# A change to a kernel

A Trainium2 kernel in raw Bass. Each change is traced through the code before it is run; then its result is given, and at the end why.

## The inputs

From the reference program:

~~~python
kernel_name = 'mk_gnn_resnorm_d1_gnn_r8_3ff2d0'
~~~

The reference program's inputs, by name, type and shape:

~~~text
x: float32 [6250, 128]
src: int32 [106250]
dst: int32 [106250]
edge_attr_5: float32 [106250, 5]
L0_gnn_Wm1: float32 [128, 5]
L0_gnn_bm1: float32 [128]
L0_gnn_Wm2: float32 [128, 128]
L0_gnn_bm2: float32 [128]
L0_gnn_Wm3: float32 [128, 128]
L0_gnn_bm3: float32 [128]
L0_gnn_ln_g: float32 [256]
L0_gnn_ln_b: float32 [256]
L0_gnn_Wu1: float32 [214, 256]
L0_gnn_bu1: float32 [214]
L0_gnn_Wu2: float32 [172, 214]
L0_gnn_bu2: float32 [172]
L0_gnn_Wu3: float32 [128, 172]
L0_gnn_bu3: float32 [128]
~~~

## The kernel

This version passes the check below. Parts that the changes do not touch are left out, as marked.

~~~python
import concourse.bass as bass
from concourse import mybir
from contextlib import ExitStack
import numpy as np
F32 = mybir.dt.float32
F32R = mybir.dt.float32r
BF16 = mybir.dt.bfloat16
I32 = mybir.dt.int32
ALU = mybir.AluOpType
ACT = mybir.ActivationFunctionType
AX = mybir.AxisListType
NODES, EDGES, D, DE = 6250, 106250, 128, 5
U1, U2 = 214, 172
P = 128
GT = 4
GE = GT * P
PIECE = 8192
PIECES = -(-EDGES // PIECE)
EPAD = PIECES * PIECE
GROUPS = EPAD // GE
TILES = EPAD // P
R = DE + 1
K54 = 9 * R
PC = R * PIECE // P
CHUNK = 2048
CG = CHUNK // GE
BODY = 2 * CG
TURNS = GROUPS // BODY
PG = PIECE // GE
W = D + 1
WH = D + 2
WL = WH + D
WIN = 64
NT = -(-NODES // P)
LASTROWS = NODES - (NT - 1) * P
ST = 4
SUPERS = -(-NT // ST)
H1, H2 = U1 // 2, U2 // 2
NB = 7
SLOPE = 0.01
EPS = 1e-5
def gnn_kernel(nc, ea, dst_t, dst_g, x, wm1, wm1t, bm1, wm2t, bm2, wm3t, bm3, ln_g, ln_b,
               wu1t, bu1, wu2t, bu2, wu3t, bu3, out):
    ctx = ExitStack()
    with ctx:
        def sb(name, shape, dt=F32):
            return ctx.enter_context(nc.sbuf_tensor(name, shape, dt))
        def sem(name):
            return ctx.enter_context(nc.semaphore(name))
        parts_dram = nc.dram_tensor("parts_dram", [PIECES, K54, PIECE], BF16)
        wparts_dram = nc.dram_tensor("wparts_dram", [3 * R, 2 * D], BF16)
        meta_dram = nc.dram_tensor("meta_dram", [3, GROUPS], I32)
        ps = ctx.enter_context(nc.psum_tensor("ps", [P, 8, 512], F32))
# ... lines 54 to 67 left out
        wu1 = sb("wu1", [P, 2, U1])
        wu2 = sb("wu2", [H1, 2, U2])
        wu3 = sb("wu3", [H2, 2, D])
        bu1c = sb("bu1c", [H1, 2])
        bu2c = sb("bu2c", [H2, 2])
        bu3b = sb("bu3b", [P, D])
        half = sb("half", [P, ST])
        eps = sb("eps", [P, ST])
        minus = sb("minus", [P, ST])
        ea_sb = sb("ea_sb", [P, PC])
        zero_pc = sb("zero_pc", [P, PC])
        ea_part = sb("ea_part", [P, 3, PC], BF16)
        gmin = sb("gmin", [GROUPS // 2, 2], I32)
        gmax = sb("gmax", [GROUPS // 2, 2], I32)
        gpar = sb("gpar", [GROUPS // 2, 2], I32)
        ghalf = sb("ghalf", [GROUPS // 2, 2], I32)
        gmeta = sb("gmeta", [GROUPS // 2, 3, 2], I32)
        base_b = sb("base_b", [P, GROUPS], I32)
        slot_row = sb("slot_row", [1, GROUPS], I32)
        span_row = sb("span_row", [1, GROUPS], I32)
# ... lines 88 to 95 left out
        onehot = sb("onehot", [P, 2, GE], F32R)
        acc = sb("acc", [P, 2, NT, W])
        shift = sb("shift", [P, NT, W])
        x_sb = sb("x_sb", [P, NT, D])
        xb = sb("xb", [P, 2, ST, D])
        agg = sb("agg", [P, 2, ST, W])
        aggT = sb("aggT", [P, ST * P])
        msg = sb("msg", [P, 2, ST, D])
        bn = sb("bn", [P, ST, 12])
        mv = sb("mv", [P, 2, ST, 2])
        rstd = sb("rstd", [P, 2, ST])
        mrs = sb("mrs", [P, 2, ST])
        nrm = sb("nrm", [P, 2, ST, 2 * D])
        nrmT = sb("nrmT", [P, 2, ST * P])
        z1, u1 = (shared[0:H1, n, :, :] for n in range(2))
        z2, u2 = (shared[0:H2, n, :, :] for n in range(2, 4))
        y = sb("y", [P, 2, ST, D])
        ybn = sb("ybn", [P, ST, 6])
        ymv = sb("ymv", [P, 2, ST, 2])
        yrstd = sb("yrstd", [P, 2, ST])
        ymrs = sb("ymrs", [P, 2, ST])
        o_sb = sb("o_sb", [P, 2, ST, D])
        gdst = shift[0:GROUPS // 2, :, :].rearrange("p a b -> p (a b)")[:, 0:2 * GE].bitcast(I32)\
            .rearrange("p (a e) -> p a e", a=2)
        node_iota = shift[:, :, :].rearrange("p a b -> p (a b)")[:, 0:NT * P]
        weights_in = sem("weights_in")
        late_in = sem("late_in")
# ... lines 123 to 125 left out
        ea_in = sem("ea_in")
        dst_in = sem("dst_in")
        consts = sem("consts")
# ... lines 129 to 132 left out
        split_step = sem("split_step")
        parts_ready = sem("parts_ready")
        parts_out = sem("parts_out")
# ... lines 136 to 142 left out
        acc_zero = sem("acc_zero")
# ... lines 144 to 167 left out
        edges_done = sem("edges_done")
        shift_in = [sem(f"shift_in{n}") for n in range(2)]
        agg_ready = sem("agg_ready")
        a1_done = sem("a1_done")
        aggT_ready = sem("aggT_ready")
        a2_done = sem("a2_done")
        msg_ready = sem("msg_ready")
        bn_ready = sem("bn_ready")
        stats_ready = sem("stats_ready")
        rstd_step = sem("rstd_step")
        nrm_ready = sem("nrm_ready")
        xb_ready = sem("xb_ready")
        t_done = sem("t_done")
        nrmT_ready = sem("nrmT_ready")
        u1_done = sem("u1_done")
        z1_ready = sem("z1_ready")
        u1_ready = sem("u1_ready")
        u2_done = sem("u2_done")
        z2_ready = sem("z2_ready")
        u2_ready = sem("u2_ready")
        u3_done = sem("u3_done")
        y_ready = sem("y_ready")
        ybn_ready = sem("ybn_ready")
        ystats_ready = sem("ystats_ready")
        yrstd_step = sem("yrstd_step")
        rstd_ready = sem("rstd_ready")
        yrstd_ready = sem("yrstd_ready")
        out_ready = sem("out_ready")
        out_stored = [sem(f"out_stored{n}") for n in range(2)]
        N_WEIGHTS, N_LATE = 5, 14
        def node_steps(eng, step, first, last):
            lo, hi = 3, 9
            for s in range(first, lo):
                step(s, s % 2, lambda q, s=s: 0 <= s + q < SUPERS, s)
            with eng.Fori(0, (hi - lo) // 2) as i:
                for j in range(2):
                    step(2 * i + lo + j, (lo + j) % 2, lambda q: True, None)
            for s in range(hi, last + 1):
                step(s, s % 2, lambda q, s=s: 0 <= s + q < SUPERS, s)
        def tiles_of(s, q, static):
            return ST if static is None or static + q < SUPERS - 1 else NT - ST * (SUPERS - 1)
        def from_tile(s, q):
            return (s + q) * ST
        block = ctx.enter_context(nc.Block())
        @block.sync
        def _(sp):
            sp.dma_start(ea_sb[:, :], ea[0]).then_inc(ea_in, 16)
            sp.dma_start(gdst[:, :, :], dst_g.rearrange("p (a e) -> p a e", a=2)).then_inc(dst_in, 16)
            sp.dma_start(dst_sb[:, :], dst_t).then_inc(dst_in, 16)
            def store_parts(q):
                sp.wait_ge(parts_ready, q + 1)
                for p in range(3):
                    rows = parts_dram[bass.ds(q, 1), 3 * R * p:3 * R * (p + 1), :]
                    sp.dma_start(rows.rearrange("q (rep r) n -> (q rep) (r n)", rep=3)
                                 .rearrange("rep (x c) -> x rep c", x=P),
                                 ea_part[:, p, :].unsqueeze(1).to_broadcast([P, 3, PC])).then_inc(parts_out, 16)
            def load_piece(q):
                sp.dma_start(ea_sb[:, :], ea[bass.ds(q, 1), :, :].rearrange("q p c -> (q p) c")).then_inc(ea_in, 16)
            sp.wait_ge(meta_step, 6)
            for kind in range(3):
# ... lines 228 to 234 left out
            def load_late():
                for dst, src in [
                    (w3t[:, :], wm3t), (bm3b[:, :], bm3.partition_broadcast(P)),
                    (wu1[:, :, :], wu1t.rearrange("(a p) m -> p a m", p=P)),
                    (wu2[:, :, :], wu2t.rearrange("(a p) m -> p a m", p=H1)),
                    (wu3[:, :, :], wu3t.rearrange("(a p) m -> p a m", p=H2)),
                    (bu3b[:, :], bu3.partition_broadcast(P)),
                ]:
                    sp.dma_start(dst, src).then_inc(late_in, 16)
                for dst, src, rows in [(lng, ln_g, P), (lnb, ln_b, P), (bu1c, bu1, H1), (bu2c, bu2, H2)]:
                    sp.dma_start(dst[:, :], src.rearrange("(a p) -> p a", p=rows),
                                 allow_slow_non_contiguous=True).then_inc(late_in, 16)
                for n in range(3):
                    a, b = n * (NT // 3), (n + 1) * (NT // 3)
                    sp.dma_start(x_sb[:, a:b, :], x[a * P:b * P, :].rearrange("(t p) f -> p t f", p=P)).then_inc(late_in, 16)
                sp.wait_ge(x_zero, 1)
                sp.dma_start(x_sb[0:LASTROWS, NT - 1, :], x[(NT - 1) * P:NODES, :]).then_inc(late_in, 16)
            sp.wait_ge(flag_ready, 1)
            general = sp.value_load(flag[0:1, 0:1], min_val=0, max_val=1)
            with sp.If(general < 1):
                def load_chunk(q, k, free):
                    if free:
                        sp.wait_ge(s2_done, q * PG + CG * (k - 1))
                    sp.dma_start(a54[:, k % 2, :], parts_dram[bass.ds(q, 1), :, k * CHUNK:(k + 1) * CHUNK]
                                 .rearrange("q r n -> (q r) n")).then_inc(chunk_in[k % 2], 16)
                def feed(q, first, store, load):
                    sp.wait_ge(parts_out, 48 * (q + 1))
                    load_chunk(q, 0, not first)
                    load_chunk(q, 1, not first)
                    if store:
                        store_parts(q + 1)
                    if load:
                        load_piece(q + 2)
                    load_chunk(q, 2, True)
                    load_chunk(q, 3, True)
                feed(0, True, True, True)
                load_late()
                with sp.Fori(1, PIECES - 2) as q:
                    feed(q, False, True, True)
                feed(PIECES - 2, False, True, False)
                feed(PIECES - 1, False, False, False)
            with sp.Else():
                load_late()
# ... lines 278 to 280 left out
                store_parts(PIECES - 1)
                sp.wait_ge(parts_out, 48 * PIECES)
                with sp.Fori(0, PIECES) as q:
                    with sp.Fori(0, PIECE // P) as k:
# ... lines 285 to 288 left out
            for n, (a, b) in enumerate([(0, 2 * ST), (2 * ST, NT)]):
                lo = max(a, 1)
                sp.dma_start(shift[0:WIN, lo:b, :], acc[WIN:P, 1, lo - 1:b - 1, :]).then_inc(shift_in[n], 16)
                sp.dma_start(shift[WIN:P, a:b, :], acc[0:WIN, 1, a:b, :]).then_inc(shift_in[n], 16)
            for s in range(SUPERS):
                t0 = s * ST * P
# ... lines 295 to 298 left out
                else:
                    sp.dma_start(out[t0:NODES, :], o_sb[0:LASTROWS, s % 2, 0, :]).then_inc(out_stored[s % 2], 16)
            sp.wait_ge(out_stored[0], 16 * ((SUPERS + 1) // 2))
            sp.wait_ge(out_stored[1], 16 * (SUPERS // 2))
        @block.scalar
        def _(act):
# ... lines 305 to 320 left out
                def first_relu(g, j, peeled):
                    act.wait_ge(s1_done, g + 1)
                    if not (peeled and g < 2):
                        act.wait_ge(s2_done, g - 1)
                    act.activation(h1[:, j % 2, :], ps[:, j % 2, :], ACT.Relu, scale=1.0 - SLOPE).then_inc(h1_ready, 1)
                def second_relu(g, j, peeled):
                    act.wait_ge(s2_done, g + 1)
                    if not (peeled and g < 2):
                        act.wait_ge(h2_ready, g - 1)
                    act.activation(relu2[:, j % 2, :], ps[:, 2 + j % 2, :], ACT.Relu, scale=1.0 - SLOPE)\
                        .then_inc(relu2_ready, 1)
                def high_part(g, j, peeled):
                    act.wait_ge(h2_ready, g + 1)
                    if not (peeled and g < 4):
                        act.wait_ge(s3_done, g - 3)
                    act.activation(h2_parts[:, j % 4, :, 0:D], h2[:, j % 2, :].rearrange("p (t f) -> p t f", t=GT),
                                   ACT.Copy).then_inc(hi_ready, 1)
                def act_edge_step(s, j, peeled):
                    first_relu(s, j, peeled)
                    if not (peeled and s < 2):
                        high_part(s - 2, (j - 2) % BODY, peeled)
                    if not (peeled and s < 1):
                        second_relu(s - 1, (j - 1) % BODY, peeled)
# ... lines 344 to 360 left out
            def copy_aggT(s, q, static):
                nt = tiles_of(s, q, static)
                act.wait_ge(a1_done, s + q + 1)
                if static is None or static + q >= 1:
                    act.wait_ge(a2_done, s + q)
                act.activation(aggT[:, 0:nt * P], ps[:, 0, 0:nt * P], ACT.Copy).then_inc(aggT_ready, 1)
            def scale_nrmT(s, static):
                n = tiles_of(s, 0, static) * P
                if static is None or static >= 1:
                    act.wait_ge(u1_done, 2 * s)
                for h in range(2):
                    act.wait_ge(t_done, 2 * s + h + 1)
                    act.activation(nrmT[:, h, 0:n], ps[:, 1 + h, 0:n], ACT.Identity,
                                   bias=lnb[:, h:h + 1], scale=lng[:, h:h + 1]).then_inc(nrmT_ready, 1)
            def add_bias(s, static, done, read, z, bank, bias, rows, ready):
                n = tiles_of(s, 0, static) * P
                for h in range(2):
                    act.wait_ge(done, 2 * s + h + 1)
                    if static is None or static >= 1:
                        act.wait_ge(read, 2 * s + h - 1)
                    act.activation(z[:, h, 0:n], ps[0:rows, bank + h, 0:n], ACT.Identity, bias=bias[:, h:h + 1])\
                        .then_inc(ready, 1)
            def normalise(s, q, par, static, half_):
                nt = tiles_of(s, q, static)
                t0 = from_tile(s, q)
                b = (par + q) % 2
                if half_ == 0:
                    act.wait_ge(rstd_ready, s + q + 1)
                    if static is None or static + q >= 2:
                        act.wait_ge(t_done, 2 * (s + q - 1))
                for t in range(nt):
                    src = msg[:, b, t, :] if half_ else x_sb[:, bass.ds(t0 + t, 1), :].rearrange("p a f -> p (a f)")
                    last = act.activation(nrm[:, b, t, half_ * D:(half_ + 1) * D], src, ACT.Identity,
                                          bias=mrs[:, b, t:t + 1], scale=rstd[:, b, t:t + 1])
                last.then_inc(nrm_ready, 1)
            def finish(s, q, par, static):
                nt = tiles_of(s, q, static)
                b = 1 - par
                act.wait_ge(yrstd_ready, s + q + 1)
                if static is None:
                    act.wait_ge(out_stored[b], (s + q - b) * 8)
                elif static + q >= 2:
                    act.wait_ge(out_stored[b], 16 * ((static + q - b) // 2))
                for t in range(nt):
                    last = act.activation(o_sb[:, b, t, :], y[:, b, t, :], ACT.Identity,
                                          bias=ymrs[:, b, t:t + 1], scale=yrstd[:, b, t:t + 1])
                last.then_inc(out_ready, 1)
            def act_step(s, par, has, static):
                if has(0):
                    scale_nrmT(s, static)
                if has(2):
                    copy_aggT(s, 2, static)
                if has(1):
                    normalise(s, 1, par, static, 0)
                if has(0):
                    add_bias(s, static, u1_done, u1_ready, z1, 3, bu1c, H1, z1_ready)
                if has(1):
                    normalise(s, 1, par, static, 1)
                if has(-1):
                    finish(s, -1, par, static)
                if has(0):
                    add_bias(s, static, u2_done, u2_ready, z2, 5, bu2c, H2, z2_ready)
            node_steps(act, act_step, -2, SUPERS)
        @block.gpsimd
        def _(pool):
            pool.memset(b2row[:, :], 0.0).then_inc(b2row_zero, 1)
            pool.iota(iota[:, :], pattern=[[1, P]], base=0, channel_multiplier=0,
                      allow_small_or_imprecise_dtypes=True).then_inc(consts, 1)
            pool.memset(zero_pc[:, :], 0.0).then_inc(split_step, 1)
            def split_piece(q, first):
                pool.wait_ge(ea_in, 16 * (q + 1))
                pool.wait_ge(split_step, 3 * q + 1)
                if not first:
                    pool.wait_ge(parts_out, 48 * q)
                pool.tensor_tensor(ea_part[:, 0, :], ea_sb[:, :], zero_pc[:, :], ALU.add).then_inc(split_step, 1)
                pool.wait_ge(split_step, 3 * q + 2)
                pool.tensor_tensor(ea_sb[:, :], ea_sb[:, :], ea_part[:, 0, :], ALU.subtract).then_inc(split_step, 1)
                pool.wait_ge(split_step, 3 * q + 3)
                pool.tensor_tensor(ea_part[:, 1, :], ea_sb[:, :], zero_pc[:, :], ALU.add).then_inc(split_step, 1)
                pool.wait_ge(split_step, 3 * q + 4)
                pool.tensor_tensor(ea_part[:, 2, :], ea_sb[:, :], ea_part[:, 1, :], ALU.subtract).then_inc(parts_ready, 1)
            split_piece(0, True)
            pool.memset(h2_parts[:, :, :, D:D + 1].bitcast(F32), 1.0).then_inc(ones_ready, 1)
            pool.memset(h2_parts[:, :, :, D + 1:WH].bitcast(F32), 0.0).then_inc(ones_ready, 1)
            pool.memset(x_sb[:, NT - 1, :], 0.0).then_inc(x_zero, 1)
            pool.memset(half[:, :], -0.5).then_inc(consts, 1)
            pool.memset(eps[:, :], EPS).then_inc(consts, 1)
            pool.memset(minus[:, :], -1.0).then_inc(consts, 1)
            pool.memset(ident[:, :], 0.0).then_inc(pool_ident, 1)
            pool.wait_ge(pool_ident, 1)
            pool.affine_select(out=ident[:, :], in_=ident[:, :], compare_op=ALU.not_equal, fill=1.0,
                               base=0, pattern=[[-1, P]], channel_multiplier=1).then_inc(pool_ident, 1)
            pool.wait_ge(flag_ready, 1)
            general = pool.value_load(flag[0:1, 0:1], min_val=0, max_val=1)
            with pool.If(general < 1):
                def low_part(g, j):
                    pool.wait_ge(hi_ready, g + 1)
                    pool.tensor_tensor(h2_parts[:, j % 4, :, WH:WL], h2[:, j % 2, :].rearrange("p (t f) -> p t f", t=GT),
                                       h2_parts[:, j % 4, :, 0:D].bitcast(F32), ALU.subtract).then_inc(lo_ready, 1)
                def piece_turn(q, split):
                    if split:
                        split_piece(q + 1, False)
                    for j in range(PG):
                        low_part(q * PG + j, j)
                piece_turn(0, True)
                with pool.Fori(1, PIECES - 1) as q:
                    piece_turn(q, True)
                piece_turn(PIECES - 1, False)
            with pool.Else():
                pool.iota(node_iota, pattern=[[1, NT * P]], base=0, channel_multiplier=0,
                          allow_small_or_imprecise_dtypes=True).then_inc(g_iota, 1)
                with pool.Fori(1, PIECES) as q:
                    split_piece(q, False)
                with pool.Fori(0, TILES) as t:
                    pool.wait_ge(g_hi_ready, t + 1)
                    pool.tensor_tensor(h2_parts[:, 0, 0, WH:WL], h2[:, 0, 0:P], h2_parts[:, 0, 0, 0:D].bitcast(F32),
                                       ALU.subtract).then_inc(g_lo_ready, 1)
            pool.wait_ge(consts, 4)
            pool.wait_ge(late_in, 16 * N_LATE)
            def add_bu3(s, par, static):
                nt = tiles_of(s, 0, static)
                if static is None or static >= 2:
                    pool.wait_ge(y_ready, s - 1)
                pool.tensor_tensor(xb[:, par, 0:nt, :], x_sb[:, bass.ds(from_tile(s, 0), nt), :],
                                   bu3b[:, :].unsqueeze(1).to_broadcast([P, nt, D]), ALU.add).then_inc(xb_ready, 1)
            def scales(n, nt, b, ready, step, used, used_per, used_from, mv_, r, m, done):
                pool.wait_ge(ready, n + 1)
                if used_from:
                    pool.wait_ge(used, (n - 1) * used_per)
                pool.tensor_tensor(r[:, b, 0:nt], mv_[:, b, 0:nt, 1], eps[:, 0:nt], ALU.add).then_inc(step, 1)
                pool.wait_ge(step, 3 * n + 1)
                pool.tensor_tensor(r[:, b, 0:nt], r[:, b, 0:nt], half[:, 0:nt], ALU.pow).then_inc(step, 1)
                pool.wait_ge(step, 3 * n + 2)
                pool.tensor_tensor(m[:, b, 0:nt], mv_[:, b, 0:nt, 0], r[:, b, 0:nt], ALU.mult).then_inc(step, 1)
                pool.wait_ge(step, 3 * n + 3)
                pool.tensor_tensor(m[:, b, 0:nt], m[:, b, 0:nt], minus[:, 0:nt], ALU.mult).then_inc(done, 1)
            def pool_step(s, par, has, static):
                if has(0):
                    add_bu3(s, par, static)
                if has(-1):
                    scales(s - 1, tiles_of(s, -1, static), 1 - par, ystats_ready, yrstd_step, out_ready, 1,
                           static is None or static >= 3, ymv, yrstd, ymrs, yrstd_ready)
                if has(2):
                    scales(s + 2, tiles_of(s, 2, static), par, stats_ready, rstd_step, nrm_ready, 2,
                           static is None or static >= 0, mv, rstd, mrs, rstd_ready)
            node_steps(pool, pool_step, -2, SUPERS)
        @block.vector
        def _(dve):
            dve.wait_ge(dst_in, 32)
            dve.tensor_reduce(gmin[:, :], gdst[:, :, :], AX.X, ALU.min).then_inc(meta_step, 1)
            dve.tensor_reduce(gmax[:, :], gdst[:, :, :], AX.X, ALU.max).then_inc(meta_step, 1)
            dve.wait_ge(meta_step, 2)
            dve.tensor_scalar(gmeta[:, 0, :], gmin[:, :], -WIN, None, ALU.bitwise_and).then_inc(meta_step, 1)
            dve.tensor_scalar(gpar[:, :], gmin[:, :], 6, 1, ALU.logical_shift_right, ALU.bitwise_and)
            dve.tensor_scalar(ghalf[:, :], gmin[:, :], 7, None, ALU.logical_shift_right).then_inc(meta_step, 1)
            dve.wait_ge(meta_step, 4)
            dve.tensor_tensor(gmeta[:, 2, :], gmax[:, :], gmeta[:, 0, :], ALU.subtract).then_inc(meta_step, 1)
            dve.scalar_tensor_tensor(out=gmeta[:, 1, :], in0=gpar[:, :], scalar=float(NT), in1=ghalf[:, :],
                                     op0=ALU.mult, op1=ALU.add).then_inc(meta_step, 1)
            dve.wait_ge(lin_mm, 1)
            dve.wait_ge(b2row_in, 16)
            dve.scalar_tensor_tensor(out=wres[:, 1, :], in0=ps[0:R, 7, 0:D], scalar=SLOPE, in1=b2row[:, :],
                                     op0=ALU.mult, op1=ALU.add)
            dve.tensor_copy(wres[:, 0, :], w1t[:, :]).then_inc(wsplit, 1)
            dve.wait_ge(wsplit, 1)
            for part in range(3):
                dve.tensor_copy(wpart[:, part, :, :], wres[:, :, :]).then_inc(wsplit, 1)
                if part < 2:
                    dve.wait_ge(wsplit, 2 + 2 * part)
                    dve.tensor_tensor(wres[:, :, :], wres[:, :, :], wpart[:, part, :, :], ALU.subtract).then_inc(wsplit, 1)
                    dve.wait_ge(wsplit, 3 + 2 * part)
            dve.memset(acc[:, :, :, :], 0.0).then_inc(acc_zero, 1)
            dve.wait_ge(meta_in, 48)
            dve.tensor_reduce(span_max[:, :], span_row[:, :], AX.X, ALU.max).then_inc(meta_step, 1)
            dve.wait_ge(meta_step, 7)
            dve.tensor_scalar(flag[:, :], span_max[:, :], float(P), None, ALU.is_ge).then_inc(flag_ready, 1)
            dve.tensor_tensor(dst_rel[:, :].rearrange("p (g t) -> p g t", t=GT),
                              dst_sb[:, :].rearrange("p (g t) -> p g t", t=GT),
                              base_b[:, :].unsqueeze(2).to_broadcast([P, GROUPS, GT]),
                              ALU.subtract).then_inc(rel_ready, 1)
            dve.wait_ge(acc_zero, 1)
            dve.wait_ge(rel_ready, 1)
            dve.wait_ge(consts, 1)
            dve.wait_ge(flag_ready, 1)
            general = dve.value_load(flag[0:1, 0:1], min_val=0, max_val=1)
            def leaky(out_, in_):
                return dve.scalar_tensor_tensor(out=out_, in0=in_, scalar=SLOPE, in1=in_, op0=ALU.mult, op1=ALU.max)
            def leaky_sum(out_, z, relu):
                return dve.scalar_tensor_tensor(out=out_, in0=z, scalar=SLOPE, in1=relu, op0=ALU.mult, op1=ALU.add)
            with dve.If(general < 1):
                def second_leaky(g, j, peeled):
                    dve.wait_ge(relu2_ready, g + 1)
                    if not (peeled and g < 2):
                        dve.wait_ge(lo_ready, g - 1)
                    leaky_sum(h2[:, j % 2, :], ps[:, 2 + j % 2, :], relu2[:, j % 2, :]).then_inc(h2_ready, 1)
                def make_onehot(g, j, peeled):
                    if not (peeled and g < 2):
                        dve.wait_ge(s3_done, g - 1)
                    dve.tensor_tensor(onehot[:, j % 2, :].rearrange("p (t n) -> p t n", n=P),
                                      iota[:, :].unsqueeze(1).to_broadcast([P, GT, P]),
                                      dst_rel[:, bass.ds(g * GT, GT)].unsqueeze(2).to_broadcast([P, GT, P]),
                                      ALU.is_equal).then_inc(onehot_ready, 1)
                def window(g):
                    slot = dve.value_load(slot_row[0:1, bass.ds(g, 1)], min_val=0, max_val=2 * NT - 1)
                    return acc[:, :, :, :].rearrange("p a b c -> p (a b) c")[:, bass.ds(slot, 1), :]\
                        .rearrange("p a c -> p (a c)")
                def add_high(g, j, peeled, dst):
                    dve.wait_ge(s3_done, g + 1)
                    if not (peeled and g < 1):
                        dve.wait_ge(acc_done, g)
                    dve.tensor_tensor(dst, ps[:, 4 + j % 2, 0:W], dst, ALU.add).then_inc(acc_hi_done, 1)
                def add_low(g, j, dst):
                    dve.wait_ge(acc_hi_done, g + 1)
                    dst = dst[:, 0:D]
                    dve.tensor_tensor(dst, ps[:, 4 + j % 2, WH:WL], dst, ALU.add).then_inc(acc_done, 1)
                LAG = 5
                def dve_edge_step(s, j, peeled, last=False):
                    adds = not (peeled and s < LAG)
                    if adds:
                        dst = window(s - LAG)
                        add_high(s - LAG, (j - LAG) % BODY, peeled, dst)
                    if not (peeled and s < 1) and not (last and s - 1 >= GROUPS):
                        second_leaky(s - 1, (j - 1) % BODY, peeled)
                    if adds:
                        add_low(s - LAG, (j - LAG) % BODY, dst)
                    if not (peeled and s < 3) and not (last and s - 3 >= GROUPS):
                        make_onehot(s - 3, (j - 3) % BODY, peeled)
                for j in range(BODY):
                    dve_edge_step(j, j, True)
                with dve.Fori(1, TURNS) as i:
                    for j in range(BODY):
                        dve_edge_step(i * BODY + j, j, False)
                for j in range(LAG):
                    dve_edge_step(GROUPS + j, j, True, True)
                dve.wait_ge(acc_done, GROUPS)
            with dve.Else():
                dve.wait_ge(g_iota, 1)
                with dve.Fori(0, TILES) as t:
                    dve.wait_ge(g_relu2_ready, t + 1)
                    leaky_sum(h2[:, 0, 0:P], ps[:, 1, 0:P], relu2[:, 0, 0:P]).then_inc(g_h2_ready, 1)
                    for w in range(NB):
                        n = t * NB + w
                        dve.tensor_scalar(onehot[:, :, :].rearrange("p a b -> p (a b)")[:, 0:NB * P],
                                          node_iota[:, w * NB * P:(w + 1) * NB * P],
                                          dst_sb[:, bass.ds(t, 1)], None, ALU.is_equal).then_inc(g_onehot, 1)
                        dve.wait_ge(g_s3_done, n + 1)
                        for bank, (a, b) in enumerate([(0, 3), (3, 6), (6, NB)]):
# ... lines 608 to 616 left out
            dve.wait_ge(edges_done, 1)
            def gather(s, q, par, static):
                nt = tiles_of(s, q, static)
                t0 = from_tile(s, q)
                b = 1 - par
                if static is not None and static + q == 2:
                    dve.wait_ge(shift_in[1], 32)
                if static is None or static + q >= 2:
                    dve.wait_ge(a1_done, s + q - 1)
                dve.tensor_tensor(agg[:, b, 0:nt, :], acc[:, 0, bass.ds(t0, nt), :], shift[:, bass.ds(t0, nt), :],
                                  ALU.add).then_inc(agg_ready, 1)
            def messages(s, q, par, static):
                nt = tiles_of(s, q, static)
                t0 = from_tile(s, q)
                b = par
                dve.wait_ge(a2_done, s + q + 1)
                dve.wait_ge(agg_ready, s + q + 1)
                if static is None or static + q >= 2:
                    dve.wait_ge(nrm_ready, 2 * (s + q - 1))
                for t in range(nt):
                    last = dve.scalar_tensor_tensor(out=msg[:, b, t, :], in0=bm3b[:, :], scalar=agg[:, b, t, D:W],
                                                    in1=ps[:, 0, t * P:(t + 1) * P], op0=ALU.mult, op1=ALU.add)
                last.then_inc(msg_ready, 1)
                if static is None or static + q >= 1:
                    dve.wait_ge(stats_ready, s + q)
                for t in range(nt):
                    dve.bn_stats(bn[:, t, 0:6], x_sb[:, bass.ds(t0 + t, 1), :].rearrange("p a f -> p (a f)"))
                dve.wait_ge(msg_ready, s + q + 1)
                for t in range(nt):
                    last = dve.bn_stats(bn[:, t, 6:12], msg[:, b, t, :])
                last.then_inc(bn_ready, 1)
            def moments(s, q, par, static):
                for t in range(tiles_of(s, q, static)):
                    last = dve.bn_aggr(mv[:, par, t, :], bn[:, t, :])
                last.then_inc(stats_ready, 1)
            def mlp_leaky(s, static, z_ready, read, read_per, u, z, ready):
                n = tiles_of(s, 0, static) * P
                for h in range(2):
                    if h == 0 and (static is None or static >= 1):
                        dve.wait_ge(read, read_per * s)
                    dve.wait_ge(z_ready, 2 * s + h + 1)
                    leaky(u[:, h, 0:n], z[:, h, 0:n]).then_inc(ready, 1)
            def residual(s, q, par, static):
                nt = tiles_of(s, q, static)
                b = 1 - par
                dve.wait_ge(u3_done, s + q + 1)
                dve.wait_ge(xb_ready, s + q + 1)
                if static is None or static + q >= 2:
                    dve.wait_ge(out_ready, s + q - 1)
                dve.tensor_tensor(y[:, b, 0:nt, :], ps[:, 7, 0:nt * P].rearrange("p (t f) -> p t f", f=D),
                                  xb[:, b, 0:nt, :], ALU.add).then_inc(y_ready, 1)
                if static is None or static + q >= 1:
                    dve.wait_ge(ystats_ready, s + q)
                dve.wait_ge(y_ready, s + q + 1)
                for t in range(nt):
                    last = dve.bn_stats(ybn[:, t, :], y[:, b, t, :])
                last.then_inc(ybn_ready, 1)
            def y_moments(s, q, par, static):
                for t in range(tiles_of(s, q, static)):
                    last = dve.bn_aggr(ymv[:, 1 - par, t, :], ybn[:, t, :])
                last.then_inc(ystats_ready, 1)
            def dve_step(s, par, has, static):
                if has(-1):
                    residual(s, -1, par, static)
                    dve.wait_ge(ybn_ready, s)
                if has(0):
                    mlp_leaky(s, static, z1_ready, u2_done, 2, u1, z1, u1_ready)
                if has(-1):
                    y_moments(s, -1, par, static)
                if has(2):
                    messages(s, 2, par, static)
                    dve.wait_ge(bn_ready, s + 3)
                if has(3):
                    gather(s, 3, par, static)
                if has(2):
                    moments(s, 2, par, static)
                if has(0):
                    mlp_leaky(s, static, z2_ready, u3_done, 1, u2, z2, u2_ready)
            node_steps(dve, dve_step, -3, SUPERS)
        @block.tensor
        def _(pe):
# ... lines 698 to 702 left out
            with pe.If(general < 1):
                def layer1(g, j, turn, peeled):
                    if j % CG == 0:
                        pe.wait_ge(chunk_in[j // CG], 16 * (turn + 1))
                    if not (peeled and g < 2):
                        pe.wait_ge(h1_ready, g - 1)
                    e0 = (j % CG) * GE
                    pe.matmul(ps[:, j % 2, :], w54[:, 0, :], a54[:, j // CG, e0:e0 + GE],
                              start=True, stop=True).then_inc(s1_done, 1)
# ... lines 712 to 723 left out
                def edge_sum(g, j, peeled):
                    pe.wait_ge(lo_ready, g + 1)
                    pe.wait_ge(onehot_ready, g + 1)
                    if not (peeled and g < 2):
                        pe.wait_ge(acc_done, g - 1)
                    for t in range(GT):
                        last = pe.matmul(ps[:, 4 + j % 2, 0:WL], onehot[:, j % 2, t * P:(t + 1) * P],
                                         h2_parts[:, j % 4, t, :], start=t == 0, stop=t == GT - 1)
                    last.then_inc(s3_done, 1)
                LAG = 4
                def pe_edge_step(s, j, turn, peeled, last=False):
                    if not last:
                        layer1(s, j, turn, peeled)
                    if not (peeled and s < 1) and not (last and s - 1 >= GROUPS):
                        layer2(s - 1, (j - 1) % BODY, peeled)
                    if not (peeled and s < LAG):
                        edge_sum(s - LAG, (j - LAG) % BODY, peeled)
# ... lines 741 to 748 left out
            with pe.Else():
                pe.wait_ge(ones_ready, 2)
                pe.sem_inc(g_s2_done, 1)
                with pe.Fori(0, TILES) as t:
# ... lines 753 to 755 left out
                    pe.matmul(ps[:, 1, 0:P], a54[:, 0, 0:P], w54[:, 1, :], start=True, stop=False)
                    pe.matmul(ps[:, 1, 0:P], h1[:, 0, 0:P], w2t[:, :], start=False, stop=True).then_inc(g_s2_done, 1)
                    pe.wait_ge(g_lo_ready, t + 1)
                    for w in range(NB):
# ... lines 760 to 769 left out
            def transpose_agg(s, q, par, static):
                nt = tiles_of(s, q, static)
                pe.wait_ge(agg_ready, s + q + 1)
                if static is None or static + q >= 1:
                    pe.wait_ge(msg_ready, s + q)
                for t in range(nt):
                    last = pe.transpose(ps[:, 0, t * P:(t + 1) * P], agg[:, par, t, 0:D], ident[:, :])
                last.then_inc(a1_done, 1)
            def product_msg(s, q, static):
                nt = tiles_of(s, q, static)
                pe.wait_ge(aggT_ready, s + q + 1)
                for t in range(nt):
                    last = pe.matmul(ps[:, 0, t * P:(t + 1) * P], aggT[:, t * P:(t + 1) * P], w3t[:, :],
                                     start=True, stop=True)
                last.then_inc(a2_done, 1)
            def transpose_nrm(s, par, static):
                nt = tiles_of(s, 0, static)
                pe.wait_ge(nrm_ready, 2 * (s + 1))
                if static is None or static >= 1:
                    pe.wait_ge(nrmT_ready, 2 * s)
                for h in range(2):
                    for t in range(nt):
                        last = pe.transpose(ps[:, 1 + h, t * P:(t + 1) * P], nrm[:, par, t, h * D:(h + 1) * D], ident[:, :])
                    last.then_inc(t_done, 1)
            def mlp_layer(s, static, in_ready, read, bank, w, act_in, rows, done):
                n = tiles_of(s, 0, static) * P
                if static is None or static >= 1:
                    pe.wait_ge(read, 2 * s)
                for k in range(2):
                    pe.wait_ge(in_ready, 2 * s + k + 1)
                    for m in range(2):
                        last = pe.matmul(ps[0:rows, bank + m, 0:n], w[:, k, m * rows:(m + 1) * rows],
                                         act_in[:, k, 0:n], start=k == 0, stop=k == 1)
                        if k == 1:
                            last.then_inc(done, 1)
            def last_layer(s, q, static):
                nt = tiles_of(s, q, static)
                if static is None or static + q >= 1:
                    pe.wait_ge(y_ready, s + q)
                for k in range(2):
                    pe.wait_ge(u2_ready, 2 * (s + q) + k + 1)
                    for t in range(nt):
                        last = pe.matmul(ps[:, 7, t * P:(t + 1) * P], u2[:, k, t * P:(t + 1) * P], wu3[:, k, :],
                                         start=k == 0 and t == 0, stop=k == 1, skip_group_check=True)
                last.then_inc(u3_done, 1)
            def pe_step(s, par, has, static):
                if has(0):
                    transpose_nrm(s, par, static)
# ... lines 818 to 828 left out
def kernel(x, src, dst, edge_attr_5, L0_gnn_Wm1, L0_gnn_bm1, L0_gnn_Wm2, L0_gnn_bm2, L0_gnn_Wm3, L0_gnn_bm3,
# ... lines 830 to 838 left out
    def tr(w):
        return np.ascontiguousarray(np.asarray(w).T)
# ... lines 841 to 854 left out
    args = [nc.dram_tensor(f"in_{k}", a.shape, mybir.dt.from_np(a.dtype), kind="ExternalInput").ap()
            for k, a in arrays.items()]
    out = nc.dram_tensor("out", (NODES, D), F32, kind="ExternalOutput").ap()
# ... lines 858 to 861 left out
~~~

## The check

Each version is built for the chip and then run in the instruction-level simulator with its race detector on. The run must end, and the outputs must be finite and agree with the reference within bounds. A version can fail by a data race, a semaphore race, a deadlock, NaN or inf, wrong values, a read of memory that it has not written, or a refusal by the build. The simulator fills memory that was never written with NaN and refuses most reads of bytes that still belong to an earlier tile.

## Change 1, to the kernel above

~~~diff
--- before.py
+++ after.py
@@ -73,7 +73,6 @@
         bu3b = sb("bu3b", [P, D])
         half = sb("half", [P, ST])
         eps = sb("eps", [P, ST])
-        minus = sb("minus", [P, ST])
         ea_sb = sb("ea_sb", [P, PC])
         zero_pc = sb("zero_pc", [P, PC])
         ea_part = sb("ea_part", [P, 3, PC], BF16)
@@ -102,7 +101,7 @@
         aggT = sb("aggT", [P, ST * P])
         msg = sb("msg", [P, 2, ST, D])
         bn = sb("bn", [P, ST, 12])
-        mv = sb("mv", [P, 2, ST, 2])
+        mv = sb("mv", [P, ST, 2])
         rstd = sb("rstd", [P, 2, ST])
         mrs = sb("mrs", [P, 2, ST])
         nrm = sb("nrm", [P, 2, ST, 2 * D])
@@ -111,7 +110,7 @@
         z2, u2 = (shared[0:H2, n, :, :] for n in range(2, 4))
         y = sb("y", [P, 2, ST, D])
         ybn = sb("ybn", [P, ST, 6])
-        ymv = sb("ymv", [P, 2, ST, 2])
+        ymv = sb("ymv", [P, ST, 2])
         yrstd = sb("yrstd", [P, 2, ST])
         ymrs = sb("ymrs", [P, 2, ST])
         o_sb = sb("o_sb", [P, 2, ST, D])
@@ -171,9 +170,10 @@
         a1_done = sem("a1_done")
         aggT_ready = sem("aggT_ready")
         a2_done = sem("a2_done")
+        stats_ready = sem("stats_ready")
+        ystats_ready = sem("ystats_ready")
         msg_ready = sem("msg_ready")
         bn_ready = sem("bn_ready")
-        stats_ready = sem("stats_ready")
         rstd_step = sem("rstd_step")
         nrm_ready = sem("nrm_ready")
         xb_ready = sem("xb_ready")
@@ -188,7 +188,6 @@
         u3_done = sem("u3_done")
         y_ready = sem("y_ready")
         ybn_ready = sem("ybn_ready")
-        ystats_ready = sem("ystats_ready")
         yrstd_step = sem("yrstd_step")
         rstd_ready = sem("rstd_ready")
         yrstd_ready = sem("yrstd_ready")
@@ -261,11 +260,11 @@
                     sp.wait_ge(parts_out, 48 * (q + 1))
                     load_chunk(q, 0, not first)
                     load_chunk(q, 1, not first)
+                    load_chunk(q, 2, True)
                     if store:
                         store_parts(q + 1)
                     if load:
                         load_piece(q + 2)
-                    load_chunk(q, 2, True)
                     load_chunk(q, 3, True)
                 feed(0, True, True, True)
                 load_late()
@@ -414,10 +413,10 @@
                     normalise(s, 1, par, static, 0)
                 if has(0):
                     add_bias(s, static, u1_done, u1_ready, z1, 3, bu1c, H1, z1_ready)
+                if has(-1):
+                    finish(s, -1, par, static)
                 if has(1):
                     normalise(s, 1, par, static, 1)
-                if has(-1):
-                    finish(s, -1, par, static)
                 if has(0):
                     add_bias(s, static, u2_done, u2_ready, z2, 5, bu2c, H2, z2_ready)
             node_steps(act, act_step, -2, SUPERS)
@@ -427,29 +426,34 @@
             pool.iota(iota[:, :], pattern=[[1, P]], base=0, channel_multiplier=0,
                       allow_small_or_imprecise_dtypes=True).then_inc(consts, 1)
             pool.memset(zero_pc[:, :], 0.0).then_inc(split_step, 1)
+            def split_quarter(q, n, first):
+                pool.wait_ge(split_step, 3 * q + n + 1)
+                if n == 0:
+                    pool.wait_ge(ea_in, 16 * (q + 1))
+                    if not first:
+                        pool.wait_ge(parts_out, 48 * q)
+                    pool.tensor_tensor(ea_part[:, 0, :], ea_sb[:, :], zero_pc[:, :], ALU.add).then_inc(split_step, 1)
+                elif n == 1:
+                    pool.tensor_tensor(ea_sb[:, :], ea_sb[:, :], ea_part[:, 0, :], ALU.subtract).then_inc(split_step, 1)
+                elif n == 2:
+                    pool.tensor_tensor(ea_part[:, 1, :], ea_sb[:, :], zero_pc[:, :], ALU.add).then_inc(split_step, 1)
+                else:
+                    pool.tensor_tensor(ea_part[:, 2, :], ea_sb[:, :], ea_part[:, 1, :], ALU.subtract).then_inc(parts_ready, 1)
             def split_piece(q, first):
-                pool.wait_ge(ea_in, 16 * (q + 1))
-                pool.wait_ge(split_step, 3 * q + 1)
-                if not first:
-                    pool.wait_ge(parts_out, 48 * q)
-                pool.tensor_tensor(ea_part[:, 0, :], ea_sb[:, :], zero_pc[:, :], ALU.add).then_inc(split_step, 1)
-                pool.wait_ge(split_step, 3 * q + 2)
-                pool.tensor_tensor(ea_sb[:, :], ea_sb[:, :], ea_part[:, 0, :], ALU.subtract).then_inc(split_step, 1)
-                pool.wait_ge(split_step, 3 * q + 3)
-                pool.tensor_tensor(ea_part[:, 1, :], ea_sb[:, :], zero_pc[:, :], ALU.add).then_inc(split_step, 1)
-                pool.wait_ge(split_step, 3 * q + 4)
-                pool.tensor_tensor(ea_part[:, 2, :], ea_sb[:, :], ea_part[:, 1, :], ALU.subtract).then_inc(parts_ready, 1)
+                for n in range(4):
+                    split_quarter(q, n, first)
             split_piece(0, True)
             pool.memset(h2_parts[:, :, :, D:D + 1].bitcast(F32), 1.0).then_inc(ones_ready, 1)
             pool.memset(h2_parts[:, :, :, D + 1:WH].bitcast(F32), 0.0).then_inc(ones_ready, 1)
             pool.memset(x_sb[:, NT - 1, :], 0.0).then_inc(x_zero, 1)
-            pool.memset(half[:, :], -0.5).then_inc(consts, 1)
-            pool.memset(eps[:, :], EPS).then_inc(consts, 1)
-            pool.memset(minus[:, :], -1.0).then_inc(consts, 1)
             pool.memset(ident[:, :], 0.0).then_inc(pool_ident, 1)
             pool.wait_ge(pool_ident, 1)
             pool.affine_select(out=ident[:, :], in_=ident[:, :], compare_op=ALU.not_equal, fill=1.0,
                                base=0, pattern=[[-1, P]], channel_multiplier=1).then_inc(pool_ident, 1)
+            pool.memset(half[:, :], -0.5).then_inc(consts, 1)
+            pool.memset(eps[:, :], EPS).then_inc(consts, 1)
+            pool.memset(acc[:, 1, :, :], 0.0).then_inc(acc_zero, 1)
+            pool.memset(acc[:, 0, NT // 2:NT, :], 0.0).then_inc(acc_zero, 1)
             pool.wait_ge(flag_ready, 1)
             general = pool.value_load(flag[0:1, 0:1], min_val=0, max_val=1)
             with pool.If(general < 1):
@@ -458,9 +462,9 @@
                     pool.tensor_tensor(h2_parts[:, j % 4, :, WH:WL], h2[:, j % 2, :].rearrange("p (t f) -> p t f", t=GT),
                                        h2_parts[:, j % 4, :, 0:D].bitcast(F32), ALU.subtract).then_inc(lo_ready, 1)
                 def piece_turn(q, split):
-                    if split:
-                        split_piece(q + 1, False)
                     for j in range(PG):
+                        if split and j % 2 == 0 and j < 8:
+                            split_quarter(q + 1, j // 2, False)
                         low_part(q * PG + j, j)
                 piece_turn(0, True)
                 with pool.Fori(1, PIECES - 1) as q:
@@ -475,8 +479,8 @@
                     pool.wait_ge(g_hi_ready, t + 1)
                     pool.tensor_tensor(h2_parts[:, 0, 0, WH:WL], h2[:, 0, 0:P], h2_parts[:, 0, 0, 0:D].bitcast(F32),
                                        ALU.subtract).then_inc(g_lo_ready, 1)
-            pool.wait_ge(consts, 4)
             pool.wait_ge(late_in, 16 * N_LATE)
+            pool.wait_ge(consts, 3)
             def add_bu3(s, par, static):
                 nt = tiles_of(s, 0, static)
                 if static is None or static >= 2:
@@ -487,22 +491,21 @@
                 pool.wait_ge(ready, n + 1)
                 if used_from:
                     pool.wait_ge(used, (n - 1) * used_per)
-                pool.tensor_tensor(r[:, b, 0:nt], mv_[:, b, 0:nt, 1], eps[:, 0:nt], ALU.add).then_inc(step, 1)
-                pool.wait_ge(step, 3 * n + 1)
+                pool.tensor_tensor(r[:, b, 0:nt], mv_[:, 0:nt, 1], eps[:, 0:nt], ALU.add).then_inc(step, 1)
+                pool.tensor_scalar(m[:, b, 0:nt], mv_[:, 0:nt, 0], -1.0, None, ALU.mult).then_inc(step, 1)
+                pool.wait_ge(step, 3 * n + 2)
                 pool.tensor_tensor(r[:, b, 0:nt], r[:, b, 0:nt], half[:, 0:nt], ALU.pow).then_inc(step, 1)
-                pool.wait_ge(step, 3 * n + 2)
-                pool.tensor_tensor(m[:, b, 0:nt], mv_[:, b, 0:nt, 0], r[:, b, 0:nt], ALU.mult).then_inc(step, 1)
                 pool.wait_ge(step, 3 * n + 3)
-                pool.tensor_tensor(m[:, b, 0:nt], m[:, b, 0:nt], minus[:, 0:nt], ALU.mult).then_inc(done, 1)
+                pool.tensor_tensor(m[:, b, 0:nt], m[:, b, 0:nt], r[:, b, 0:nt], ALU.mult).then_inc(done, 1)
             def pool_step(s, par, has, static):
-                if has(0):
-                    add_bu3(s, par, static)
                 if has(-1):
                     scales(s - 1, tiles_of(s, -1, static), 1 - par, ystats_ready, yrstd_step, out_ready, 1,
                            static is None or static >= 3, ymv, yrstd, ymrs, yrstd_ready)
                 if has(2):
                     scales(s + 2, tiles_of(s, 2, static), par, stats_ready, rstd_step, nrm_ready, 2,
                            static is None or static >= 0, mv, rstd, mrs, rstd_ready)
+                if has(0):
+                    add_bu3(s, par, static)
             node_steps(pool, pool_step, -2, SUPERS)
         @block.vector
         def _(dve):
@@ -529,7 +532,7 @@
                     dve.wait_ge(wsplit, 2 + 2 * part)
                     dve.tensor_tensor(wres[:, :, :], wres[:, :, :], wpart[:, part, :, :], ALU.subtract).then_inc(wsplit, 1)
                     dve.wait_ge(wsplit, 3 + 2 * part)
-            dve.memset(acc[:, :, :, :], 0.0).then_inc(acc_zero, 1)
+            dve.memset(acc[:, 0, 0:NT // 2, :], 0.0).then_inc(acc_zero, 1)
             dve.wait_ge(meta_in, 48)
             dve.tensor_reduce(span_max[:, :], span_row[:, :], AX.X, ALU.max).then_inc(meta_step, 1)
             dve.wait_ge(meta_step, 7)
@@ -538,7 +541,7 @@
                               dst_sb[:, :].rearrange("p (g t) -> p g t", t=GT),
                               base_b[:, :].unsqueeze(2).to_broadcast([P, GROUPS, GT]),
                               ALU.subtract).then_inc(rel_ready, 1)
-            dve.wait_ge(acc_zero, 1)
+            dve.wait_ge(acc_zero, 3)
             dve.wait_ge(rel_ready, 1)
             dve.wait_ge(consts, 1)
             dve.wait_ge(flag_ready, 1)
@@ -583,8 +586,8 @@
                         second_leaky(s - 1, (j - 1) % BODY, peeled)
                     if adds:
                         add_low(s - LAG, (j - LAG) % BODY, dst)
-                    if not (peeled and s < 3) and not (last and s - 3 >= GROUPS):
-                        make_onehot(s - 3, (j - 3) % BODY, peeled)
+                    if not (peeled and s < 2) and not (last and s - 2 >= GROUPS):
+                        make_onehot(s - 2, (j - 2) % BODY, peeled)
                 for j in range(BODY):
                     dve_edge_step(j, j, True)
                 with dve.Fori(1, TURNS) as i:
@@ -625,29 +628,34 @@
                     dve.wait_ge(a1_done, s + q - 1)
                 dve.tensor_tensor(agg[:, b, 0:nt, :], acc[:, 0, bass.ds(t0, nt), :], shift[:, bass.ds(t0, nt), :],
                                   ALU.add).then_inc(agg_ready, 1)
+            def x_stats(s, q, static):
+                nt = tiles_of(s, q, static)
+                t0 = from_tile(s, q)
+                if static is None or static + q >= 1:
+                    dve.wait_ge(stats_ready, s + q)
+                for t in range(nt):
+                    dve.bn_stats(bn[:, t, 0:6], x_sb[:, bass.ds(t0 + t, 1), :].rearrange("p a f -> p (a f)"))
             def messages(s, q, par, static):
                 nt = tiles_of(s, q, static)
-                t0 = from_tile(s, q)
                 b = par
                 dve.wait_ge(a2_done, s + q + 1)
                 dve.wait_ge(agg_ready, s + q + 1)
                 if static is None or static + q >= 2:
                     dve.wait_ge(nrm_ready, 2 * (s + q - 1))
+                if static is None or static + q >= 1:
+                    dve.wait_ge(rstd_ready, s + q)
                 for t in range(nt):
                     last = dve.scalar_tensor_tensor(out=msg[:, b, t, :], in0=bm3b[:, :], scalar=agg[:, b, t, D:W],
                                                     in1=ps[:, 0, t * P:(t + 1) * P], op0=ALU.mult, op1=ALU.add)
                 last.then_inc(msg_ready, 1)
-                if static is None or static + q >= 1:
-                    dve.wait_ge(stats_ready, s + q)
-                for t in range(nt):
-                    dve.bn_stats(bn[:, t, 0:6], x_sb[:, bass.ds(t0 + t, 1), :].rearrange("p a f -> p (a f)"))
                 dve.wait_ge(msg_ready, s + q + 1)
                 for t in range(nt):
                     last = dve.bn_stats(bn[:, t, 6:12], msg[:, b, t, :])
                 last.then_inc(bn_ready, 1)
             def moments(s, q, par, static):
-                for t in range(tiles_of(s, q, static)):
-                    last = dve.bn_aggr(mv[:, par, t, :], bn[:, t, :])
+                nt = tiles_of(s, q, static)
+                for t in range(nt):
+                    last = dve.bn_aggr(mv[:, t, :], bn[:, t, :])
                 last.then_inc(stats_ready, 1)
             def mlp_leaky(s, static, z_ready, read, read_per, u, z, ready):
                 n = tiles_of(s, 0, static) * P
@@ -666,23 +674,26 @@
                 dve.tensor_tensor(y[:, b, 0:nt, :], ps[:, 7, 0:nt * P].rearrange("p (t f) -> p t f", f=D),
                                   xb[:, b, 0:nt, :], ALU.add).then_inc(y_ready, 1)
                 if static is None or static + q >= 1:
-                    dve.wait_ge(ystats_ready, s + q)
+                    dve.wait_ge(yrstd_ready, s + q)
                 dve.wait_ge(y_ready, s + q + 1)
                 for t in range(nt):
                     last = dve.bn_stats(ybn[:, t, :], y[:, b, t, :])
                 last.then_inc(ybn_ready, 1)
             def y_moments(s, q, par, static):
-                for t in range(tiles_of(s, q, static)):
-                    last = dve.bn_aggr(ymv[:, 1 - par, t, :], ybn[:, t, :])
+                nt = tiles_of(s, q, static)
+                for t in range(nt):
+                    last = dve.bn_aggr(ymv[:, t, :], ybn[:, t, :])
                 last.then_inc(ystats_ready, 1)
             def dve_step(s, par, has, static):
                 if has(-1):
                     residual(s, -1, par, static)
                     dve.wait_ge(ybn_ready, s)
+                if has(2):
+                    x_stats(s, 2, static)
+                if has(-1):
+                    y_moments(s, -1, par, static)
                 if has(0):
                     mlp_leaky(s, static, z1_ready, u2_done, 2, u1, z1, u1_ready)
-                if has(-1):
-                    y_moments(s, -1, par, static)
                 if has(2):
                     messages(s, 2, par, static)
                     dve.wait_ge(bn_ready, s + 3)
~~~

### Trace

1. The diff, in order.
   - `minus` goes; `mv` and `ymv` lose their two-slot dimension and become [P, ST, 2].
   - `stats_ready` and `ystats_ready` are declared elsewhere.
   - SP `feed`: chunk 2 is loaded before `store_parts`/`load_piece`.
   - ACT: `finish(s,-1)` moves ahead of `normalise(...,1)`.
   - Pool: the split is cut into quarters, run at j = 0, 2, 4, 6 between `low_part`s. The `half`/`eps` memsets move, `consts` totals 3, and Pool zeroes two parts of `acc`.
   - `scales`: negation comes first, by `tensor_scalar`. `add_bu3` moves to the end of the step.
   - DVE: memset of `acc[:, 0, 0:NT // 2, :]`, wait `acc_zero` 3, `make_onehot` lag 3 to 2, `x_stats` split off `messages`, waits on `rstd_ready`/`yrstd_ready`, `y_moments` earlier.

2. Sizes: PG = 16, CG = 4, BODY = 8, PIECES = 13, GROUPS = 208, TURNS = 26, NT = 49, SUPERS = 13.

3. SP order. Can chunk 2 in front of `store_parts(q+1)` close a cycle? It waits `s2_done` >= 16q+4, so layer 2 of group 16q+3, fed by chunk 0. Edge sums up to then need Pool's `low_part`s. Pool's quarter 0 for piece q+1 waits `ea_in` 16(q+2), from a load issued in feed(q-1), and `parts_out` 48(q+1), already met at the head of feed(q). For q = 0 the load of piece 1 lies in omitted lines and is unchanged. No cycle. The buffer is safe: chunk 0 was last read by group 16q+3.

4. `store_parts(q+1)` then waits `parts_ready` q+2, given by quarter 3 after `low_part(16q+5)`. That group comes from chunk 1. ACT reaches `high_part(16q+5)` in its step 16q+7, whose `first_relu` needs group 16q+7, still chunk 1. Chunk 3 is needed only from group 16q+12. This closes for q = 0, 5 and 11; piece 12 splits nothing.

5. Quarter counts. `split_step` starts at 1 and gains 3 per piece; quarters wait 3q+1, 3q+2, 3q+3, 3q+4, the old values. The Trainium skill's GPSIMD page says consecutive Pool instructions are no barrier between cores; each dependent quarter still has its semaphore wait. `load_piece(q+2)` follows the wait on `parts_ready` q+2, so `ea_sb` is not overwritten early.

6. `acc`. Written: [0, 0:24] by DVE, [0, 24:49] and [1, 0:49] by Pool, together everything. Three increments exist and DVE waits for 3, so no subset can meet it. Pool's memsets precede its `flag_ready` wait and need only piece 0's data and `pool_ident`. DVE gives `flag_ready` before waiting `acc_zero`. No cycle.

7. `consts`: iota, half, eps make 3; Pool waits 3. DVE's wait for 1 is met by iota, the first of the three on Pool's queue. No printed line still names `minus` or waits for 4.

8. One-hot lag 2. At DVE step s, `make_onehot(s-2)` waits `s3_done` >= s-3, so `edge_sum(s-4)`, which runs in PE step s. Does that need something DVE gives later? It needs `onehot_ready` s-3 (made in DVE step s-2), `acc_done` >= s-5 (`add_low(s-6)`, step s-1) and `lo_ready` s-3 (h2 from DVE step s-3). Ahead of it on PE, `layer2(s-1)` is already required by `second_leaky(s-1)`, earlier in the same DVE step. At s = 20: edge sum 16 needs onehot 16 (step 18), add 14 (step 19), h2 16 (step 17). No cycle.

9. Ends of that loop: peeled steps 2 to 7 make 0 to 5; turn 1, j = 0 makes 6; step 207 makes 205; tail steps 208 and 209 make 206 and 207 in slots 0 and 1. Step 209 waits `s3_done` 206, edge sum 205, which needs `acc_done` 204, given by add 203 in step 208. The slot is free because edge sum g-2 has finished.

10. `scales`. r add gives 3n+1, m gives 3n+2, pow waits 3n+2 and gives 3n+3, and the final product waits 3n+3. All operands are ordered. The product is (-mean)·r, the same value. m is written earlier, but still after the `used` wait: n = 2 waits `nrm_ready` 2 or `out_ready` 1, so the reader of item 0 is done. `tensor_scalar` with SBUF fp32 operands touches no PSUM.

11. Single `mv`. `moments(n)` follows `messages(n)`, which waits `rstd_ready` >= n; that increment follows both mv reads of n-1 through `step`. Item 0 skips it, item 1 waits 1. Pool gives it in step n-3, needing `stats_ready` n from DVE's step n-3 and `nrm_ready` 2(n-2). No cycle.

12. Single `ymv`. `residual(n)` waits `yrstd_ready` >= n, which implies `ystats_ready` >= n, so the removed wait protecting `ybn` is covered. Pool gives it in step n at its head, after `add_bu3(n-1)`; that needs no later DVE work.

13. `add_bu3(s)` last: first used by `residual(s)` in DVE step s+1. Before it, `scales(s+2)` needs `stats_ready` s+3 from DVE step s, which holds only `residual(s-1)` and needs `xb_ready` s. This closes at s = 0, 5 and 12.

14. ACT: `finish(s-1)` waits `yrstd_ready` s, from `y_moments` early in DVE step s, now ahead of the z1 leaky. `residual(s-1)` needs the last layer of s-1. PE's place for it is left out (`pe_step`). It cannot stand behind layer 2 of s, because DVE runs `residual(s-1)` before giving u1 of s. The delayed `normalise(s+1, 1)` is consumed by `transpose_nrm` of s+1, the next step. No cycle is visible.

15. `x_stats`. It writes `bn[:, t, 0:6]` after `stats_ready` >= n, so the earlier aggregate has read it. The `bn_ready` increment comes from a later DVE instruction on the same strict FIFO queue, and DVE waits for it before `bn_aggr`.

16. Who orders x_sb's load before `x_stats(-2, 2)`? Formerly the read came after `a2_done`; now it comes before that wait, after `gather` in step -3. SP's issue order does not order DMA completion. `gather` of item 0 needs `shift_in[0]`, whose wait is not printed, so DVE's start-up waits lie partly in the omitted lines, and `late_in` may stand with them. This stays open: the deciding lines are left out.

17. Weighing: every printed count and slot closes. The riskiest new access is Pool's and DVE's reuse of single `mv`/`ymv`, closed by `dve.wait_ge(rstd_ready, s + q)` and `dve.wait_ge(yrstd_ready, s + q)`. The remaining risk is a data race on `x_sb` in the first `x_stats`, which only an unseen line can decide. The forecast is a pass.

Verdict before the run: it passes the check (chance of passing: 77 in 100).

### Result

The version passed the check.

## Why change 1 passed

A near version was refused by the build:

~~~text
AssertionError: tensor_scalar on nc.gpsimd: op0=add and op1=pow must each be one of bypass, add, subtract, mult, max, min, is_equal, is_gt, is_ge, is_le, is_lt, the Pool engine's TENSOR_SCALAR op set (neuron-cc: NCC_IXCG966 "Instruction engine check failed (Pool)"; a bit-vector op pair is a Vector-engine-only form there, NCC_IBIR766). not_equal and the bit-vector ops run on nc.vector.tensor_scalar; divide, pow, mod and abs_max on neither engine's tensor_scalar
  line 502, in _: node_steps(pool, pool_step, -2, SUPERS)
  line 198, in node_steps: step(s, s % 2, lambda q, s=s: 0 <= s + q < SUPERS, s)
[cut]
~~~

From that version to this one (the hunks that bear on the fault; 5 others are left out):

~~~diff
--- before.py
+++ after.py
@@ -72,4 +72,6 @@
         bu2c = sb("bu2c", [H2, 2])
         bu3b = sb("bu3b", [P, D])
+        half = sb("half", [P, ST])
+        eps = sb("eps", [P, ST])
         ea_sb = sb("ea_sb", [P, PC])
         zero_pc = sb("zero_pc", [P, PC])
@@ -449,4 +451,6 @@
             pool.affine_select(out=ident[:, :], in_=ident[:, :], compare_op=ALU.not_equal, fill=1.0,
                                base=0, pattern=[[-1, P]], channel_multiplier=1).then_inc(pool_ident, 1)
+            pool.memset(half[:, :], -0.5).then_inc(consts, 1)
+            pool.memset(eps[:, :], EPS).then_inc(consts, 1)
             pool.memset(acc[:, 1, :, :], 0.0).then_inc(acc_zero, 1)
             pool.memset(acc[:, 0, NT // 2:NT, :], 0.0).then_inc(acc_zero, 1)
@@ -477,4 +481,5 @@
                                        ALU.subtract).then_inc(g_lo_ready, 1)
             pool.wait_ge(late_in, 16 * N_LATE)
+            pool.wait_ge(consts, 3)
             def add_bu3(s, par, static):
                 nt = tiles_of(s, 0, static)
@@ -487,11 +492,11 @@
                 if used_from:
                     pool.wait_ge(used, (n - 1) * used_per)
-                pool.tensor_scalar(r[:, b, 0:nt], mv_[:, 0:nt, 1], EPS, -0.5, ALU.add, ALU.pow).then_inc(step, 1)
+                pool.tensor_tensor(r[:, b, 0:nt], mv_[:, 0:nt, 1], eps[:, 0:nt], ALU.add).then_inc(step, 1)
                 pool.tensor_scalar(m[:, b, 0:nt], mv_[:, 0:nt, 0], -1.0, None, ALU.mult).then_inc(step, 1)
-                pool.wait_ge(step, 2 * n + 2)
+                pool.wait_ge(step, 3 * n + 2)
+                pool.tensor_tensor(r[:, b, 0:nt], r[:, b, 0:nt], half[:, 0:nt], ALU.pow).then_inc(step, 1)
+                pool.wait_ge(step, 3 * n + 3)
                 pool.tensor_tensor(m[:, b, 0:nt], m[:, b, 0:nt], r[:, b, 0:nt], ALU.mult).then_inc(done, 1)
             def pool_step(s, par, has, static):
-                if has(0):
-                    add_bu3(s, par, static)
                 if has(-1):
                     scales(s - 1, tiles_of(s, -1, static), 1 - par, ystats_ready, yrstd_step, out_ready, 1,
~~~

The tightest place shown by a run is the inverse deviation in `scales`. The passing code forms it with two Pool `tensor_tensor` instructions: `ALU.add` against `eps`, then `r[:, b, 0:nt], half[:, 0:nt], ALU.pow`.

The near version fused them into `pool.tensor_scalar(r[:, b, 0:nt], mv_[:, 0:nt, 1], EPS, -0.5, ALU.add, ALU.pow)`. The build refused it because `pow` is outside the Pool TENSOR_SCALAR op set. That rule comes from the message.

The only `tensor_scalar` left in `scales` uses `-1.0, None, ALU.mult`, and `mult` is in the listed set. The split form needs `half` and `eps` back. Their two memsets plus the iota make three `consts` increments, which `pool.wait_ge(consts, 3)` collects. With three `step` increments per item, the waits become `3 * n + 2` before the power and `3 * n + 3` before the last product.

The single-slot `mv` and `ymv` are kept right by `dve.wait_ge(rstd_ready, s + q)` and `dve.wait_ge(yrstd_ready, s + q)`. The refused build ended before any simulation, so its other differences were not run.

The trace in hindsight. The forecast was right. Steps 8 to 13 decided it; their counts hold on recount. Step 10 is incomplete: it says the `tensor_scalar` "touches no PSUM" but tests only memory and dtype, never whether `mult` belongs to Pool's op set, and it does not ask whether Pool takes `ALU.pow`, the op for which the near version's `tensor_scalar` was refused; the `tensor_tensor` form of it already stood in the kernel before the change, which passes. Step 3 rested partly on an omitted load of piece 1, step 14 on the partly omitted `pe_step`, and step 16 stayed open on DVE's omitted start-up waits. The pass settles for the simulator that the early `x_stats` read of `x_sb` raised no race and that the new orders caused no hang; it settles nothing about the chip.

To carry over. When scalar arithmetic on `nc.gpsimd` is rewritten or fused, check every op of a `tensor_scalar` against the Pool set named by the builder, since `pow` is accepted here in `tensor_tensor` and refused in `tensor_scalar`. Then recount the step semaphore for the new number of instructions.
